# A change to a kernel

A Trainium2 kernel in raw Bass. Each change is traced through the code before it is run; then its result is given, and at the end why.

## The inputs

From the reference program:

~~~python
kernel_name = 'mk_flamingo_gated_d2_seqx_r8_d89b05'
~~~

The reference program's inputs, by name, type and shape:

~~~text
x: float32 [16, 64, 256]
ctx_2048: float32 [16, 64, 256]
mask_BxS2_ik0: int32 [16, 64]
g_xattn: float32 [2]
g_ffn: float32 [2]
L0_xattn_Wq: float32 [256, 256]
L0_xattn_bq: float32 [256]
L0_xattn_Wk: float32 [256, 256]
L0_xattn_bk: float32 [256]
L0_xattn_Wv: float32 [256, 256]
L0_xattn_bv: float32 [256]
L0_xattn_Wo: float32 [256, 256]
L0_xattn_bo: float32 [256]
L0_xattn_ln_gamma: float32 [256]
L0_xattn_ln_beta: float32 [256]
L0_xattn_residual_scale: float32 []
L0_ffn_rw1: float32 [256, 128]
L0_ffn_rw2: float32 [128, 8]
L0_ffn_w1: float32 [8, 256, 1024]
L0_ffn_b1: float32 [8, 1024]
L0_ffn_w2: float32 [8, 1024, 256]
L0_ffn_b2: float32 [8, 256]
L1_ffn_gate_weight: float32 [64, 256]
L1_ffn_inv_mapping: int32 [8, 8]
L1_ffn_mask_up_W: float32 [8, 256, 8]
L1_ffn_gate_W: float32 [8, 176, 256]
L1_ffn_gate_qa: float32 [8, 8, 8, 256]
L1_ffn_gate_qb: float32 [8, 8, 176, 8]
L1_ffn_gate_scale: float32 [8, 176]
L1_ffn_up_W: float32 [8, 176, 256]
L1_ffn_up_qa: float32 [8, 8, 8, 256]
L1_ffn_up_qb: float32 [8, 8, 176, 8]
L1_ffn_up_scale: float32 [8, 176]
L1_ffn_down_W: float32 [8, 256, 176]
L1_ffn_down_qa: float32 [8, 8, 8, 176]
L1_ffn_down_qb: float32 [8, 8, 256, 8]
L1_ffn_down_scale: float32 [8, 256]
L1_ffn_sh_gate_W: float32 [352, 256]
L1_ffn_sh_up_W: float32 [352, 256]
L1_ffn_sh_down_W: float32 [256, 352]
~~~

## The kernel

This version passes the check below. Parts that the changes do not touch are left out, as marked.

~~~python
from contextlib import ExitStack
import concourse.bass as bass
from concourse import mybir
ALU = mybir.AluOpType
ACT = mybir.ActivationFunctionType
AX = mybir.AxisListType
F32 = mybir.dt.float32
F32R = mybir.dt.float32r
I32 = mybir.dt.int32
ds = bass.ds
P = 128
B, S, D = 16, 64, 256
T = B * S
NT = T // P
KT = D // P
NH, HD = 16, 16
HT = P // HD
HP = NH // 2
VC = HD + 1
E0, I0 = 8, 1024
# ... lines 21 to 25 left out
NSLOT, ST = 15, 256
XW = D + 2
CG, CB = 4, 3
NS = 2
KR = K1 * R1
CH = 512
NCH = T // CH
TC = CH // P
# ... lines 34 to 37 left out
CLIP = 50.0
QSCALE = 1.0 / float(HD) ** 0.5
RES_MAX = 0.3
WX, WL, WD, WA, WN = 0, 1024, 1408, 1920, 2176
SD, SN = 3 * P * KT, 3 * P * KT + 2 * D
UB = 64
# ... lines 44 to 49 stand in the diff
    def __call__(self, instruction):
        instruction.then_inc(self.sem, 1)
        self.n += 1
    def wait(self):
        self.engine.wait_ge(self.sem, self.base + self.n)
def apart(engine, turns):
    engine.sem_inc(turns, 1)
def each(ap, n):
    p, a = ap.shape
    return ap.unsqueeze(2).broadcast_to([p, a, n])
def rows(ap, n):
    p, a = ap.shape
    return ap.unsqueeze(1).broadcast_to([p, n, a])
def build(nc, x_in, ctxT_in, ctxTt_in, ctx2_in, mask_in, gx_in, gf_in, wq_in, wk_in, wv_in, wo_in, bqk_in,
          rows_in, rs_in, rw1_in, rw2_in, w1_in, b1_in, w2_in, b2_in, gw_in, inv_in, mu_in, wf_in, sc_in,
          ws_in, out):
    with ExitStack() as ctx:
        psum = [ctx.enter_context(nc.psum_tensor(f"bank{i}", [P, 512], F32)) for i in range(8)]
        def buf(name, shape, dt=F32, where=ctx):
            return where.enter_context(nc.sbuf_tensor(name, shape, dt))
        def sem(name):
            return ctx.enter_context(nc.semaphore(name))
        x = buf("x", [P, NT, D])
# ... lines 73 to 78 stand in the diff
        var = buf("var", [P, NT])
        mhalf = buf("mhalf", [P, NT])
        raw = buf("raw", [P, 2 * 2048])
# ... lines 82 to 90 left out
        ones = buf("ones", [P, P], F32)
        cnt = buf("cnt", [P, 2, E0], F32)
        actv = buf("actv", [P, 2, E0], F32)
# ... lines 94 to 99 stand in the diff
        turns = sem("turns")
        xg = nc.dram_tensor("moe_rows", (NSLOT * ST, XW), F32).ap()
# ... lines 102 to 119 stand in the diff
            rows_ready, turned = sem("norm_rows_ready"), sem("norm_turned")
            def __init__(self, hn, norms, turns):
                self.hn, self.halves, self.tiles = hn, 2 * norms, NT * turns
            def tile_statistics(self, v, tiles, src):
                for t in tiles:
                    v(nc.vector.bn_stats(stats[:, t, :], src[:, t, :]))
            def statistics(self, dve, v, scale2=None, src=None, before=None, stats_done=False):
                src = x if src is None else src
                for half in range(2):
                    tiles = slice(half * NT // 2, (half + 1) * NT // 2)
# ... lines 130 to 140 left out
                    else:
                        nc.vector.tensor_scalar(var[:, tiles], mv[:, tiles, 1], scale2, EPS, ALU.mult,
                                                ALU.add).then_inc(self.var_ready, 1)
# ... lines 144 to 149 left out
            def normalise(self, dve, src=None):
                src = x if src is None else src
                for t in range(NT):
                    if t % (NT // 2) == 0:
                        dve.wait_ge(self.rstd_ready, self.halves + t // (NT // 2) + 1)
                    nc.vector.tensor_scalar(self.hn[:, t, :], src[:, t, :], mv[:, t, 0:1], rstd[:, t:t + 1],
                                            ALU.subtract, ALU.mult).then_inc(self.rows_ready, 1)
# ... lines 157 to 173 left out
        hn = hx[:, 0, :, 0:D]
# ... lines 175 to 199 left out
        def const_row(pe, w2c, e):
            pe.wait_ge(ce_in[e % CB], 16 * (e // CB + 1))
            for m in range(C0):
                at = 32 * (m % CG)
                last = nc.tensor.matmul(psum[7][at:at + E0, 0:D], gb[:, e * C0 + m, :],
                                        w2c[e % CB][:, m * D:(m + 1) * D], start=(e == 0 and m < CG),
                                        stop=(e == E0 - 1 and m >= C0 - CG))
            last.then_inc(ce_done, 1)
        with ExitStack() as s1:
            def buf1(name, shape, dt=F32):
                return buf(name, shape, dt, s1)
            kT = buf1("kT", [P, KT, T])
            qT = buf1("qT", [P, KT, T])
            oT = buf1("oT", [P, KT, T])
            wo = buf1("wo", [P, KT, D])
            wv = buf1("wv", [P, KT, D])
# ... lines 216 to 228 stand in the diff
            n1 = Norm(hn, 0, 0)
            k_done, q_done, h_ready = sem("k_done"), sem("q_done"), sem("h_ready")
            ld_b1, gb_zero = sem("ld_b1"), sem("gb_zero")
# ... lines 232 to 234 left out
            with ExitStack() as s1a:
                ctxT = buf("ctxT", [P, KT, T], F32, s1a)
                hT = buf("hT", [P, KT, T], F32, s1a)
                wq = buf("wq", [P, KT, D], F32, s1a)
                wk = buf("wk", [P, KT, D], F32, s1a)
                bqk = buf("bqk", [P, 2, KT], F32, s1a)
# ... lines 241 to 244 left out
                b1 = buf("b1", [P, E0 * C0], F32, s1a)
# ... lines 246 to 263 stand in the diff
                        for j in range(1, 3):
                            sp.dma_start(cst[j * E0:(j + 1) * E0, :], b2_in).then_inc(ld["rest"], 16)
                        for h in range(2):
                            sp.dma_start(xg.rearrange("(r h p) d -> h p r d", h=2, p=P)[h],
                                         rows(zrow[:, h, :], NSLOT)).then_inc(xg_zero, 16)
                        sp.dma_start(xacc.rearrange("(r p) d -> p r d", p=P),
# ... lines 270 to 276 stand in the diff
                        nc.gpsimd.memset(gb[:, :, :], 0.0).then_inc(gb_zero, 1)
                        g(nc.gpsimd.memset(zrow[:, :, :], 0.0))
                        g(nc.gpsimd.memset(cst[:, :], 0.0))
                        g.wait()
# ... lines 281 to 286 stand in the diff
                        nc.gpsimd.affine_select(out=ident[:, :], in_=ident[:, :], compare_op=ALU.not_equal, fill=1.0,
                                                base=0, pattern=[[-1, P]], channel_multiplier=1
                                                ).then_inc(const_ready, 1)
                        g(nc.gpsimd.affine_select(out=hmask[:, :], in_=hmask[:, :], compare_op=ALU.is_ge, fill=0.0,
                                                  base=0, pattern=[[-HD, HT]], channel_multiplier=1))
# ... lines 292 to 297 stand in the diff
                            pool.wait_ge(vx_zero, h + 1)
                            nc.gpsimd.memset(vx[h * S:(h + 1) * S, :, :, h * VC + HD:h * VC + HD + 1], 1.0
                                             ).then_inc(vx_zero, 1)
                        pool.wait_ge(vx_zero, 3)
# ... lines 302 to 312 stand in the diff
                        v(nc.vector.tensor_scalar(mcol[:, 0, :], mflt[:, :], 0.5, None, ALU.is_gt))
                        dve.wait_ge(ld["small"], 48)
                        v(nc.vector.tensor_scalar(rs2[:, 0:1], rsr[:, :], 0.0, RES_MAX, ALU.max, ALU.min))
# ... lines 316 to 326 stand in the diff
                                    last = nc.tensor.matmul(psum[4 + m * NCH + c][:, :], wk[:, k, m * P:(m + 1) * P],
# ... lines 328 to 336 stand in the diff
                                for k in range(KT):
                                    last = nc.tensor.matmul(psum[m * NCH + c][:, :], wq[:, k, m * P:(m + 1) * P],
                                                            hT[:, k, c * CH:(c + 1) * CH], start=(k == 0),
                                                            stop=(k == KT - 1))
                                last.then_inc(q_done, 1)
# ... lines 342 to 355 stand in the diff
                            nc.scalar.activation(gb[:, part, e:e + 1].rearrange("p c o -> p (c o)"), b1[:, part],
# ... lines 357 to 373 stand in the diff
                                nc.scalar.activation(qT[:, m, c * CH:(c + 1) * CH], psum[m * NCH + c][:, :],
                                                     ACT.Identity, bias=bqk[:, 0, m:m + 1], scale=QSCALE)
            with ExitStack() as s2:
                cv = buf("cv", [P, XR, KT, P], F32, s2)
                sc = buf("sc", [P, XC, CH], F32, s2)
# ... lines 379 to 381 left out
                cv_in = [sem2(f"cv_in{j}") for j in range(XR)]
                v_done, vx_ready, s_done, sc_ready = sem2("v_done"), sem2("vx_ready"), sem2("s_done"), sem2("sc_ready")
                p_ready, pv_done, rc_ready, o_ready = (sem2("p_ready"), sem2("pv_done"), sem2("rc_ready"),
# ... lines 385 to 387 left out
                with nc.Block() as block:
                    @block.sync
                    def _(sp):
                        with sp.Fori(0, NI) as it:
                            for j in range(XR):
                                sp.wait_ge(v_done, XR * it + j + 1)
# ... lines 394 to 397 left out
                    def _(pool):
# ... lines 399 to 405 stand in the diff
                        pe.sem_inc(s_done, XC)
                        def values(tile):
                            n, s = tile
                            pe.wait_ge(o_copied, n + 1)
                            pe.wait_ge(cv_in[s], 16 * ((n - s) // XR) + 16 if isinstance(n, int)
# ... lines 411 to 413 left out
                                                        start=(k == 0), stop=(k == KT - 1))
# ... lines 415 to 430 stand in the diff
                            pe.wait_ge(o_ready, n + 1)
                            pe.wait_ge(vx_ready, 2 * (2 * n + 2))
                            pe.wait_ge(p_ready, 2 * n + 2 + XC)
# ... lines 434 to 441 left out
                        def turn(tile):
                            n, s = tile
                            pe.wait_ge(o_ready, n + 1 + XR)
# ... lines 445 to 449 left out
                        def step(tile, nxt, _):
# ... lines 451 to 455 left out
                            pe.wait_ge(vx_ready, 4 * (tile[0] + 1))
# ... lines 457 to 466 stand in the diff
                            dve.wait_ge(v_done, n + 1 + XR)
                            dve.wait_ge(pv_done, 2 * n + 2)
                            for g in range(2):
                                bank = psum[s][:, 0:D].rearrange("p (q h d) -> p q h d", h=2, d=HD)
                                own = slice(g * S, (g + 1) * S)
                                for h in range(2):
                                    nc.vector.tensor_tensor(
                                        vx[h * S:(h + 1) * S, 2 * s + g, :, h * VC:h * VC + HD], bank[own, :, h, :],
                                        lrow[own, 0, :].rearrange("p (q h d) -> p q h d", h=2, d=HD)[:, :, h, :],
# ... lines 476 to 485 stand in the diff
                            dve.wait_ge(pv_done, 2 * n + 2 + XC)
                            dve.wait_ge(o_ready, n + 1)
                            heads = psum[6 + s][:, 0:HP * 2 * VC].rearrange("p (h c) -> p h c", c=VC)
# ... lines 489 to 491 left out
                            nc.vector.tensor_tensor(o[:, s, :, :], heads[:, :, 0:HD], each(rc[:, s, :], HD),
                                                    ALU.mult).then_inc(o_ready, 1)
                        def step(tile, nxt, _):
# ... lines 495 to 503 left out
                    def _(act):
                        nc.scalar.preload_act_table(ACT.Exp)
                        act.sem_inc(p_ready, XC)
                        act.sem_inc(pv_done, XC)
                        act.sem_inc(o_turned, XR)
                        act.sem_inc(o_copied, XR)
                        def exponentials(tile):
# ... lines 511 to 517 stand in the diff
                                                     scale=mcol[:, 0, ds(b, 1)]).then_inc(p_ready, 1)
                        def step(tile, nxt, _):
# ... lines 520 to 522 left out
                            act.wait_ge(o_turned, n + 1 + XR)
# ... lines 524 to 529 left out
            with ExitStack() as s3:
                dl = buf("dl", [P, NT, D], F32, s3)
                hT = buf("hT3", [P, KT, T], F32, s3)
# ... lines 533 to 539 stand in the diff
                nd, n2 = Norm(dl, 1, 1), Norm(hn, 2, 1)
                w2x = buf("w2x", [P, 2048], F32, s3)
                w2c.append(w2x[:, :])
                hT_ready, r1_done, rg_ready, lg_done = sem("h3_ready"), sem("r1_done"), sem("rg_ready"), sem("lg_done")
                with nc.Block() as block:
                    @block.sync
                    def _(sp):
                        sp.dma_start(rw1[:, :, :], rw1_in.rearrange("(k p) m -> p k m", p=P)).then_inc(ld3, 16)
                        sp.dma_start(rw2[:, :], rw2_in).then_inc(ld3, 16)
                        for e in range(2, E0):
                            if e >= CB:
                                sp.wait_ge(ce_done, e - CB + 1)
# ... lines 552 to 558 stand in the diff
                        nc.gpsimd.iota(steps[:, :], pattern=[[ST, 4]], base=0, channel_multiplier=0, **exact)
# ... lines 560 to 575 left out
                        nd.power(pool)
# ... lines 577 to 587 stand in the diff
                        n2.transpose(pe)
# ... lines 589 to 595 left out
                        for t in range(NT):
                            if t % TC == 0:
                                pe.wait_ge(rg_ready, t // TC + 1)
# ... lines 599 to 622 stand in the diff
                        v.wait()
                        def onto_stream(half):
                            for t in range(half * NT // 2, (half + 1) * NT // 2):
                                v(nc.vector.scalar_tensor_tensor(x[:, t, :], dl[:, t, :], rstd2[:, t:t + 1],
# ... lines 627 to 637 stand in the diff
                                                 ).then_inc(hT_ready, 1)
                        act.wait_ge(n2.rows_ready, n2.tiles + NT)
                        nc.scalar.activation(nh[:, :, :], hn, ACT.Copy).then_inc(nh_ready, 1)
# ... lines 641 to 644 left out
        with ExitStack() as s4:
# ... lines 646 to 658 left out
            xs_in, b1_sem = [sem4(f"xs_in{s}") for s in range(4)], [sem4(f"b1_in{s}") for s in range(4)]
# ... lines 660 to 671 left out
            with nc.Block() as block:
                @block.sync
                def _(sp):
                    for done in tile_sems:
                        sp.sem_clear(done)
                    def weights(i):
# ... lines 678 to 684 left out
                        else:
                            sp.dma_start(halves(raw1[s], 0), w1[:, :, 0:CH]).then_inc(w1_in_sem[s], 16)
                            sp.dma_start(halves(raw1[s], 1), w1[:, :, CH:2 * CH]).then_inc(w1b_in, 16)
# ... lines 688 to 694 left out
                        sp.dma_start(b1s[:, i % 4, :], b1_in[:, ds(e * C0, C0)]).then_inc(b1_sem[i % 4], 16)
                    def tokens(i):
                        if i >= 4:
                            sp.wait_ge(y_added, 32 * (i - 3))
                        sp.dma_start(xs[:, i % 4, :, :], xg[ST * i:ST * (i + 1), :].rearrange("(t p) d -> p t d", p=P)
                                     ).then_inc(xs_in[i % 4], 16)
                    sp.wait_ge(routing_ready, 1)
                    for i in range(3):
                        weights(i)
                    sp.wait_ge(placed, 16 * 2 * NT)
# ... lines 705 to 710 left out
                def _(pool):
# ... lines 712 to 715 left out
                    for h in range(2):
                        for bound, fill in ((far, -FAR), (lo_b, MASKED)):
                            part = bound[h * S:(h + 1) * S, :]
# ... lines 719 to 728 left out
                    for i in range(NSLOT):
# ... lines 730 to 732 left out
                        for t in range(2):
                            pool.wait_ge(y_ready, 2 * i + t + 1)
                            nc.gpsimd.indirect_dma_start(xacc, bass.IndirectOffsetOnAxis(
                                ap=xs[:, i % 4, t, D:D + 1].bitcast(I32), axis=0), yb[:, i % 2, t, :], None,
# ... lines 737 to 742 stand in the diff
# ... lines 743 to 746 left out
# ... lines 747 to 752 stand in the diff
# ... lines 753 to 760 left out
                    def turn(i):
                        pe.wait_ge(xs_in[i % 4], 16 * (i // 4 + 1))
                        pe.wait_ge(xlo_ready, i - 1)
                        for t in range(2):
                            for k in range(KT):
                                at = k * ST + t * P
# ... lines 767 to 1034 left out
        with ExitStack() as s5:
# ... lines 1036 to 1043 left out
            kx_ready = sem("kx6_ready")
# ... lines 1045 to 1049 left out
            with nc.Block() as block:
                @block.sync
                def _(sp):
                    sp.dma_start(ctxT[:, :, :], ctxT_in.rearrange("(k p) t -> p k t", p=P)).then_inc(ld5, 16)
# ... lines 1054 to 1064 left out
                def _(pool):
                    g = pool_steps
# ... lines 1067 to 1073 stand in the diff
                        last = nc.tensor.transpose(psum[t // TC][:, (t % TC) * P:(t % TC + 1) * P],
                                                   wts[:, t, :], ident[:, :])
# ... lines 1076 to 1116 left out
            with ExitStack() as s6:
# ... lines 1118 to 1125 left out
                cv_in = [sem(f"cv6_in{j}") for j in range(XC)]
                vx_zero, qs_ready, vx_ready = sem("vx6_zero"), sem("qs6_ready"), sem("vx6_ready")
                s_done, s_read, e_ready = sem("s6_done"), sem("s6_read"), sem("e6_ready")
# ... lines 1129 to 1131 left out
                with nc.Block() as block:
                    @block.sync
                    def _(sp):
                        with sp.Fori(0, NI) as it:
                            for j in range(XC):
                                sp.wait_ge(vx_ready, 2 * (XC * it + j + 1))
                                src = ctx2_in[ds(XC * it + j, 1)].rearrange("o s d -> (o s) d")
                                for h in range(2):
                                    sp.dma_start(cv[h * S:(h + 1) * S, j, :], src).then_inc(cv_in[j], 16)
# ... lines 1141 to 1151 stand in the diff
                                                    whi[:, h, WN:WN + SN].bitcast(F32), ALU.subtract
                                                    ).then_inc(ws_ready, 1)
                    @block.tensor
                    def _(pe):
                        pe.sem_inc(s_done, XC)
                        pe.sem_inc(pv_done, XC)
                        def scores(tile, k):
                            n, s = tile
                            if k == 0:
                                pe.wait_ge(kx_ready, KT * (2 * n + 2))
# ... lines 1162 to 1170 left out
                            last.then_inc(s_done, 1)
# ... lines 1172 to 1702 left out
                def wait(engine, name, value):
                    if not isinstance(value, int) or value > 0:
                        engine.wait_ge(q8[name], value)
# ... lines 1706 to 1860 left out
                        def body(prev, i, nxt):
                            if i is not None:
                                n, c = i["n"], i["c"]
                                wait(dve, "qa_done", n + 1)
                                wait(dve, "we_ready", n + 1)
                                nc.vector.tensor_tensor(waf, psum[2][:, :], we[:, c, :], ALU.mult
                                                        ).then_inc(q8["waf_ready"], 1)
                                wait(dve, "wahi_ready", n + 1)
                                nc.vector.tensor_tensor(walo[:, :], waf, wahi[:, :].bitcast(F32), ALU.subtract
                                                        ).then_inc(q8["walo_ready"], 1)
                            if nxt is not None:
                                mix(nxt)
                            if prev is not None:
                                m, cp = prev["n"], prev["c"]
                                wait(dve, "dq_done", m + 1)
                                nc.vector.tensor_tensor(h1f[UB:P, :], psum[7][UB:P, :], we[UB:P, cp, :], ALU.mult
                                                        ).then_inc(q8["wadf_ready"], 1)
                                wait(dve, "wadhi_ready", m + 1)
                                nc.vector.tensor_tensor(h1lo[UB:P, cp, :], h1f[UB:P, :],
                                                        h1hi[UB:P, cp, :].bitcast(F32), ALU.subtract
                                                        ).then_inc(q8["wadlo_ready"], 1)
                            if i is not None:
                                n, c = i["n"], i["c"]
                                wait(dve, "dn_done", TC * (n - 1))
                                wait(dve, "t_done", 3 * n + 2)
                                wait(dve, "sg_ready", 2 * n + 1)
                                wait(dve, "hlo_ready", 2 * n)
                                nc.vector.tensor_tensor(h0f, sg0, psum[5][:, :], ALU.mult
                                                        ).then_inc(q8["hf_ready"], 1)
                            if prev is not None:
                                accumulate(prev, [0])
                            if i is not None:
                                wait(dve, "t_done", 3 * n + 3)
                                wait(dve, "sg_ready", 2 * n + 2)
                                nc.vector.tensor_tensor(h1f[0:IB, :], sg1[:, :], psum[6][UB:UB + IB, :], ALU.mult
                                                        ).then_inc(q8["hf_ready"], 1)
                            if prev is not None:
                                accumulate(prev, range(1, TC))
                            if i is not None:
                                wait(dve, "hhi_ready", 2 * n + 1)
                                nc.vector.tensor_tensor(h0lo[:, c, :], h0f, h0hi[:, c, :].bitcast(F32),
                                                        ALU.subtract).then_inc(q8["hlo_ready"], 1)
                                wait(dve, "hhi_ready", 2 * n + 2)
                                nc.vector.tensor_tensor(h1lo[0:IB, c, :], h1f[0:IB, :],
                                                        h1hi[0:IB, c, :].bitcast(F32), ALU.subtract
                                                        ).then_inc(q8["hlo_ready"], 1)
# ... lines 1907 to 1926 left out
                        def body(prev, i, nxt):
                            if i is not None:
                                n, c = i["n"], i["c"]
                                wait(act, "we_done", n + 1)
                                wait(act, "wadf_ready", n - 1)
                                nc.scalar.activation(we[:, c, :], psum[3][:, :], ACT.Copy).then_inc(q8["we_ready"], 1)
                                wait(act, "waf_ready", n + 1)
                                nc.scalar.activation(wahi[:, :], waf, ACT.Copy).then_inc(q8["wahi_ready"], 1)
                            if i is not None and i["c"] == 1:
                                high(i, 1)
                            if nxt is not None:
                                mix(nxt)
                            if prev is not None:
                                m, cp = prev["n"], prev["c"]
                                wait(act, "wadf_ready", m + 1)
                                nc.scalar.activation(h1hi[UB:P, cp, :], h1f[UB:P, :], ACT.Copy
                                                     ).then_inc(q8["wadhi_ready"], 1)
                            if i is not None:
                                n, c = i["n"], i["c"]
                                wait(act, "t_done", 3 * n + 1)
                                wait(act, "hf_ready", 2 * n)
                                nc.scalar.activation(sg0, psum[4][:, :], ACT.Silu).then_inc(q8["sg_ready"], 1)
                                wait(act, "t_done", 3 * n + 3)
                                nc.scalar.activation(sg1[:, :], psum[6][0:IB, :], ACT.Silu).then_inc(q8["sg_ready"], 1)
                                wait(act, "hf_ready", 2 * n + 1)
                                nc.scalar.activation(h0hi[:, c, :], h0f, ACT.Copy).then_inc(q8["hhi_ready"], 1)
                                wait(act, "hf_ready", 2 * n + 2)
                                nc.scalar.activation(h1hi[0:IB, c, :], h1f[0:IB, :], ACT.Copy
                                                     ).then_inc(q8["hhi_ready"], 1)
                                if c == 0:
                                    high(i, 0)
# ... lines 1958 to 1993 left out
        n, _, c = a.shape
# ... lines 1995 to 1998 left out
        rest = np.concatenate([a[:, P:], gap, tail], axis=1)
# ... lines 2000 to 2035 left out
~~~

## The check

Each version is built for the chip and then run in the instruction-level simulator with its race detector on. The run must end, and the outputs must be finite and agree with the reference within bounds. A version can fail by a data race, a semaphore race, a deadlock, NaN or inf, wrong values, a read of memory that it has not written, or a refusal by the build. The simulator fills memory that was never written with NaN and refuses most reads of bytes that still belong to an earlier tile.

## Change 1, to the kernel above

~~~diff
--- before.py
+++ after.py
@@ -44,6 +44,7 @@
 NSC = 3 * P + D
 MS = 3 * K1
 XC, XR = 4, 2
+NR = P // 32
 class Steps:
     def __init__(self, engine, sem, base=0):
         self.engine, self.sem, self.base, self.n = engine, sem, base, 0
@@ -73,6 +74,7 @@
         ident = buf("ident", [P, P])
         hmask = buf("hmask", [P, HT])
         tg = buf("tg", [P, 4])
+        pmask = buf("pmask", [P, 6])
         stats = buf("stats", [P, NT, 6])
         mv = buf("mv", [P, NT, 2])
         rstd = buf("rstd", [P, NT])
@@ -94,6 +96,7 @@
         const3 = sem("const3")
         ex_ready, lm_ready, cnt_ready, cnt_done = sem("ex_ready"), sem("lm_ready"), sem("cnt_ready"), sem("cnt_done")
         ce_done, ce_copied, nh_ready = sem("ce_done"), sem("ce_copied"), sem("nh_ready")
+        nmr_ready = sem("nmr_ready")
         ce_in = [sem(f"ce_in{j}") for j in range(CB)]
         runs_ready, rank_done, pos_ready = sem("runs_ready"), sem("rank_done"), sem("pos_ready")
         dve_steps, pool_steps = Steps(nc.vector, sem("dve_step")), Steps(nc.gpsimd, sem("pool_step"))
@@ -102,18 +105,22 @@
         xacc = nc.dram_tensor("moe_sum", (T + ST, D), F32).ap()
         xg_zero, routing_ready = sem("xg_zero"), sem("routing_ready")
         y_added = sem("y_added")
-        def split_keys(pool, keysT, kx, kx_ready, b, j):
+        def split_keys(pool, keysT, kx, kx_ready, b, j, mask):
             for k in range(KT):
                 keys = keysT[:, k, ds(b * S, S)]
-                nc.gpsimd.tensor_tensor(kx[:, j, k, :, :], rows(keys, HT), each(hmask[:, :], S), ALU.mult
+                nc.gpsimd.tensor_tensor(kx[:, j, k, :, :], rows(keys, mask.shape[1]), each(mask, S), ALU.mult
                                         ).then_inc(kx_ready, 1)
-        def over_tiles(engine, step):
+        def over_tiles(engine, step, unrolled=False):
             def body(it, last):
                 for s in range(XR):
                     after = [(XR * it + s + d, (s + d) % XR) for d in range(3)]
                     step(*(None if last and s + d >= XR else after[d] for d in range(3)))
-            with engine.Fori(0, NT // XR - 1) as it:
-                body(it, False)
+            if unrolled:
+                for it in range(NT // XR - 1):
+                    body(it, False)
+            else:
+                with engine.Fori(0, NT // XR - 1) as it:
+                    body(it, False)
             body(NT // XR - 1, True)
         class Norm:
             var_ready, rstd_ready = sem("norm_var_ready"), sem("norm_rstd_ready")
@@ -216,13 +223,15 @@
             lrow = buf1("lrow", [P, 4, D])
             mcol = buf1("mcol", [P, 2, B])
             rs2 = buf1("rs2", [P, 2])
+            gm = buf1("gm", [P, 2, D])
+            nmr = buf1("nmr", [P, NT // 2])
             zrow = buf1("zrow", [P, 2, XW])
             w2c = [raw[:, 0:2048], raw[:, 2048:4096]]
-            kx = buf1("kx", [P, XC, KT, HT, S])
+            kx = buf1("kx", [P, XC, KT, 2, S])
             kx_ready = sem("kx_ready")
             vx = buf1("vx", [P, XC, HP, 2 * VC])
             vx_zero = sem("vx_zero")
-            ld = {n: sem(f"ld_{n}") for n in ("wk", "wqk", "rest", "small", "mask")}
+            ld = {n: sem(f"ld_{n}") for n in ("wk", "wq", "rest", "small", "mask", "rows")}
             ld_x, ld_ctx = [sem(f"ld_x{h}") for h in range(2)], [sem(f"ld_ctx{h}") for h in range(2)]
             const_ready, cst_zero = sem("const_ready"), sem("cst_zero")
             act_step = sem("act_step1")
@@ -246,18 +255,17 @@
                 with nc.Block() as block:
                     @block.sync
                     def _(sp):
-                        sp.dma_start(wk[:, :, :], wk_in.rearrange("(k p) d -> p k d", p=P)).then_inc(ld["wk"], 16)
                         for h in range(2):
                             sp.dma_start(x[:, h * 4:h * 4 + 4, :],
                                          x_in.rearrange("(t p) d -> p t d", p=P)[:, h * 4:h * 4 + 4, :]
                                          ).then_inc(ld_x[h], 16)
-                        sp.dma_start(wq[:, :, :], wq_in.rearrange("(k p) d -> p k d", p=P)).then_inc(ld["wqk"], 16)
                         sp.dma_start(rsr[:, :], rs_in.partition_broadcast(P)).then_inc(ld["small"], 16)
                         sp.dma_start(g4[:, 0:2], gx_in.partition_broadcast(P)).then_inc(ld["small"], 16)
                         sp.dma_start(g4[:, 2:4], gf_in.partition_broadcast(P)).then_inc(ld["small"], 16)
+                        sp.dma_start(wq[:, :, :], wq_in.rearrange("(k p) d -> p k d", p=P)).then_inc(ld["wq"], 16)
+                        sp.dma_start(lrow[:, :, :], rows_in.partition_broadcast(P)).then_inc(ld["rows"], 16)
                         sp.dma_start(wv[:, :, :], wv_in.rearrange("(k p) d -> p k d", p=P)).then_inc(ld["rest"], 16)
                         sp.dma_start(wo[:, :, :], wo_in.rearrange("(k p) d -> p k d", p=P)).then_inc(ld["rest"], 16)
-                        sp.dma_start(lrow[:, :, :], rows_in.partition_broadcast(P)).then_inc(ld["rest"], 16)
                         for h in range(2):
                             sp.dma_start(mraw[h * S:(h + 1) * S, :], mask_in).then_inc(ld["mask"], 16)
                         sp.wait_ge(cst_zero, 1)
@@ -270,7 +278,7 @@
                                      rows(zrow[:, 0, 0:D], (T + ST) // P)).then_inc(xg_zero, 16)
                         for e in range(2):
                             load_w2(sp, e)
-                        sp.wait_ge(ld["rest"], 80)
+                        sp.wait_ge(ld["rest"], 64)
                     @block.gpsimd
                     def _(pool):
                         g = pool_steps
@@ -281,6 +289,7 @@
                         nc.gpsimd.iota(zrow[:, :, D:D + 1].rearrange("p h o -> p (h o)").bitcast(I32),
                                        pattern=[[P, 2]], base=T, channel_multiplier=1).then_inc(cst_zero, 1)
                         nc.gpsimd.memset(mhalf[:, :], -0.5)
+                        nc.gpsimd.memset(ones[:, :], 1.0)
                         g(nc.gpsimd.memset(ident[:, :], 0.0))
                         g(nc.gpsimd.memset(hmask[:, :], 1.0))
                         g.wait()
@@ -292,6 +301,10 @@
                         g.wait()
                         g(nc.gpsimd.affine_select(out=hmask[:, :], in_=hmask[:, :], compare_op=ALU.is_ge, fill=0.0,
                                                   base=HD - 1, pattern=[[HD, HT]], channel_multiplier=-1))
+                        g.wait()
+                        g(nc.gpsimd.tensor_tensor(pmask[:, 0:4], hmask[:, 0:4], hmask[:, 4:8], ALU.add))
+                        g.wait()
+                        g(nc.gpsimd.tensor_tensor(pmask[:, 4:6], pmask[:, 0:2], pmask[:, 2:4], ALU.add))
                         n1.power(pool)
                         nc.gpsimd.memset(vx[:, :, :, :], 0.0).then_inc(vx_zero, 1)
                         for h in range(2):
@@ -302,11 +315,12 @@
                         g.wait()
                         pool.wait_ge(act_step, 2 + KT)
                         for j in range(XC):
-                            split_keys(pool, kT, kx, kx_ready, j, j)
+                            split_keys(pool, kT, kx, kx_ready, j, j, pmask[:, 4:6])
                     @block.vector
                     def _(dve):
                         v = dve_steps
                         n1.statistics(dve, v, before=lambda half: dve.wait_ge(ld_x[half], 16))
+                        n1.normalise(dve)
                         dve.wait_ge(ld["mask"], 32)
                         v(nc.vector.tensor_copy(mflt[:, :], mraw[:, :]))
                         v.wait()
@@ -316,11 +330,16 @@
                         v.wait()
                         v(nc.vector.tensor_scalar(mcol[:, 1, :], mcol[:, 0, :], -1.0, CLIP, ALU.add, ALU.mult))
                         v(nc.vector.tensor_tensor(rs2[:, 1:2], rs2[:, 0:1], rs2[:, 0:1], ALU.mult))
-                        n1.normalise(dve)
+                        dve.wait_ge(ld["rows"], 16)
+                        dve.wait_ge(act_step, 1)
+                        v(nc.vector.tensor_scalar(gm[:, :, :], lrow[:, 2:4, :], tg[:, 0:1], None, ALU.mult))
+                        v.wait()
+                        dve.wait_ge(n1.rows_ready, n1.tiles + NT)
+                        v(nc.vector.tensor_tensor(x[:, :, :], x[:, :, :], rows(gm[:, 1, :], NT), ALU.add))
                     @block.tensor
                     def _(pe):
                         pe.wait_ge(ld["wk"], 16)
-                        for c in range(NCH):
+                        def keys(c):
                             pe.wait_ge(ld_ctx[c], 16)
                             for m in range(KT):
                                 for k in range(KT):
@@ -328,9 +347,11 @@
                                                             ctxT[:, k, c * CH:(c + 1) * CH], start=(k == 0),
                                                             stop=(k == KT - 1))
                                 last.then_inc(k_done, 1)
+                        keys(0)
                         pe.wait_ge(const_ready, 1)
                         n1.transpose(pe)
-                        pe.wait_ge(ld["wqk"], 32)
+                        keys(1)
+                        pe.wait_ge(ld["wq"], 16)
                         pe.wait_ge(h_ready, 4)
                         for m in range(KT):
                             for c in range(NCH):
@@ -342,14 +363,15 @@
                     @block.scalar
                     def _(act):
                         a = Steps(act, act_step)
+                        act.dma_start(b1[:, :], b1_in).then_inc(ld_b1, 16)
+                        act.dma_start(bqk[:, :, :], bqk_in.rearrange("p (j k) -> p j k", j=2)
+                                      ).then_inc(ld_b1, 16)
+                        act.dma_start(wk[:, :, :], wk_in.rearrange("(k p) d -> p k d", p=P)).then_inc(ld["wk"], 16)
                         for c in range(NCH):
                             cols = slice(c * CH, (c + 1) * CH)
                             act.dma_start(ctxT[:, :, cols], ctxT_in.rearrange("(k p) t -> p k t", p=P)[:, :, cols]
                                           ).then_inc(ld_ctx[c], 16)
-                        act.dma_start(bqk[:, :, :], bqk_in.rearrange("p (j k) -> p j k", j=2)
-                                      ).then_inc(ld["wqk"], 16)
-                        act.dma_start(b1[:, :], b1_in).then_inc(ld_b1, 16)
-                        act.wait_ge(ld_b1, 16)
+                        act.wait_ge(ld_b1, 32)
                         act.wait_ge(gb_zero, 1)
                         for e in range(E0):
                             part = slice(e * C0, (e + 1) * C0)
@@ -357,17 +379,18 @@
                                                  ACT.Gelu)
                         act.wait_ge(ld["small"], 48)
                         a(nc.scalar.activation(tg[:, :], g4[:, :], ACT.Tanh))
-                        act.wait_ge(ld["wqk"], 32)
                         a(nc.scalar.mul(bqk[:, 0, :], bqk[:, 0, :], QSCALE))
                         a.wait()
-                        for c in range(NCH):
+                        def keys(c):
                             for m in range(KT):
                                 act.wait_ge(k_done, c * KT + m + 1)
                                 a(nc.scalar.activation(kT[:, m, c * CH:(c + 1) * CH], psum[4 + m * NCH + c][:, :],
                                                        ACT.Identity, bias=bqk[:, 1, m:m + 1]))
+                        keys(0)
                         for j in range(4):
                             nc.scalar.activation(hT[:, :, 2 * P * j:2 * P * (j + 1)], n1.turned_bank(act, j),
                                                  ACT.Copy).then_inc(h_ready, 1)
+                        keys(1)
                         for m in range(KT):
                             for c in range(NCH):
                                 act.wait_ge(q_done, m * NCH + c + 1)
@@ -399,7 +422,7 @@
                         with pool.Fori(1, NI) as it:
                             for j in range(XC):
                                 pool.wait_ge(s_done, XC * it + j + 1)
-                                split_keys(pool, kT, kx, kx_ready, XC * it + j, j)
+                                split_keys(pool, kT, kx, kx_ready, XC * it + j, j, pmask[:, 4:6])
                     @block.tensor
                     def _(pe):
                         pe.sem_inc(v_done, XR)
@@ -415,16 +438,17 @@
                             last.then_inc(v_done, 1)
                         def scores(tile):
                             n, s = tile
+                            pe.wait_ge(sc_ready, NR * n + NR * XR)
                             for h in range(2):
                                 j = 2 * s + h
                                 pe.wait_ge(kx_ready, KT * (2 * n + h + 1))
-                                pe.wait_ge(sc_ready, 2 * n + h + 1)
-                                for hp in range(HP):
-                                    k, q = hp // (HP // KT), 2 * (hp % (HP // KT))
-                                    last = nc.tensor.matmul(psum[2 + j][:, hp * S:(hp + 1) * S],
-                                                            kx[:, j, k, q:q + 2, :],
-                                                            qT[:, k, ds((2 * n + h) * S, S)],
-                                                            start=True, stop=True)
+                                for k in range(KT):
+                                    at = (h * KT + k) * S
+                                    for r in range(NR):
+                                        own = slice(32 * r, 32 * r + 32)
+                                        last = nc.tensor.matmul(psum[2 + r][:, at:at + S], kx[own, j, k, :, :],
+                                                                qT[own, k, ds((2 * n + h) * S, S)],
+                                                                start=True, stop=True)
                                 last.then_inc(s_done, 1)
                         def product(tile):
                             n, s = tile
@@ -457,10 +481,10 @@
                             turn(tile)
                         scores((0, 0))
                         values((0, 0))
-                        over_tiles(pe, step)
+                        over_tiles(pe, step, unrolled=True)
                     @block.vector
                     def _(dve):
-                        dve.sem_inc(sc_ready, XC)
+                        dve.sem_inc(sc_ready, NR * XR)
                         dve.sem_inc(o_ready, XR)
                         def values(tile):
                             n, s = tile
@@ -476,10 +500,13 @@
                                         ALU.add).then_inc(vx_ready, 1)
                         def clip(tile):
                             n, s = tile
-                            for h in range(2):
-                                dve.wait_ge(s_done, 2 * n + h + 1 + XC)
-                                dve.wait_ge(p_ready, 2 * n + h + 1)
-                                nc.vector.tensor_scalar(sc[:, 2 * s + h, :], psum[2 + 2 * s + h][:, :], CLIP, -CLIP,
+                            dve.wait_ge(s_done, 2 * n + 2 + XC)
+                            dve.wait_ge(p_ready, 2 * n + 2)
+                            pair = sc[:, 2 * s:2 * s + 2, :].rearrange("p j (k r q) -> p j k r q", k=KT, r=NR)
+                            for r in range(NR):
+                                part = psum[2 + r][:, 0:2 * KT * S]
+                                nc.vector.tensor_scalar(pair[:, :, :, r, :],
+                                                        part.rearrange("p (j k q) -> p j k q", j=2, k=KT), CLIP, -CLIP,
                                                         ALU.min, ALU.max).then_inc(sc_ready, 1)
                         def divide(tile):
                             n, s = tile
@@ -511,7 +538,7 @@
                             n, s = tile
                             for h in range(2):
                                 b, j = 2 * n + h, 2 * s + h
-                                act.wait_ge(sc_ready, b + 1 + XC)
+                                act.wait_ge(sc_ready, NR * (n + 1) + NR * XR)
                                 act.wait_ge(pv_done, b + 1)
                                 apart(act, turns)
                                 nc.scalar.activation(pt[:, j, :], sc[:, j, :], ACT.Exp, bias=mcol[:, 1, ds(b, 1)],
@@ -533,7 +560,6 @@
                 rw1 = buf("rw1", [P, KT, P], F32, s3)
                 rw2 = buf("rw2", [P, E0], F32, s3)
                 rg = buf("rg", [P, T], F32, s3)
-                gm = buf("gm", [P, 2, D], F32, s3)
                 rstd2 = buf("rstd2", [P, NT], F32, s3)
                 ld3 = sem("ld_router")
                 wo_done = sem("wo_done")
@@ -552,7 +578,6 @@
                             load_w2(sp, e)
                     @block.gpsimd
                     def _(pool):
-                        nc.gpsimd.memset(ones[:, :], 1.0)
                         exact = dict(allow_small_or_imprecise_dtypes=True)
                         nc.gpsimd.memset(runs[:, :, :, :], 0.0)
                         nc.gpsimd.iota(rev[:, :], pattern=[[-1, E0]], base=E0, channel_multiplier=0, **exact)
@@ -577,11 +602,14 @@
                         n2.power(pool)
                     @block.tensor
                     def _(pe):
+                        for j in range(NT // 2):
+                            nc.tensor.matmul(psum[j][:, :], ones[0:1, :], rows(lrow[0:1, 1, :], 2), start=True,
+                                             stop=False)
                         for t in range(NT):
                             for k in range(KT):
                                 last = nc.tensor.matmul(psum[t // 2][:, (t % 2) * D:(t % 2 + 1) * D],
-                                                        oT[:, k, t * P:(t + 1) * P], wo[:, k, :], start=(k == 0),
-                                                        stop=(k == KT - 1))
+                                                        oT[:, k, t * P:(t + 1) * P], wo[:, k, :], start=False,
+                                                        stop=(t % 2 == 1 and k == KT - 1))
                             last.then_inc(wo_done, 1)
                         for e in range(E0 - 2):
                             const_row(pe, w2c, e)
@@ -599,24 +627,17 @@
                             last = nc.tensor.matmul(psum[6][:, t * E0:(t + 1) * E0], rg[:, t * P:(t + 1) * P],
                                                     rw2[:, :], start=True, stop=True)
                         last.then_inc(lg_done, 1)
-                        for e in range(E0 - 2, E0):
-                            const_row(pe, w2c, e)
                     @block.vector
                     def _(dve):
                         v = dve_steps
-                        v(nc.vector.tensor_scalar(gm[:, :, :], lrow[:, 2:4, :], tg[:, 0:1], None, ALU.mult))
-                        v.wait()
-                        v(nc.vector.tensor_tensor(x[:, :, :], x[:, :, :], rows(gm[:, 1, :], NT), ALU.add))
-                        for j in range(NT // 2):
-                            dve.wait_ge(wo_done, 2 * j + 2)
-                            v(nc.vector.tensor_tensor(dl[:, 2 * j:2 * j + 2, :],
-                                                      psum[j][:, :].rearrange("p (t d) -> p t d", t=2),
-                                                      rows(lrow[:, 1, :], 2), ALU.add))
-                            v.wait()
-                            nd.tile_statistics(v, range(2 * j, 2 * j + 2), dl)
+                        wide = [psum[t // 2][:, (t % 2) * D:(t % 2 + 1) * D] for t in range(NT)]
+                        for t in range(NT):
+                            if t % 2 == 0:
+                                dve.wait_ge(wo_done, t + 2)
+                            v(nc.vector.bn_stats(stats[:, t, :], wide[t]))
                         nd.statistics(dve, v, scale2=rs2[:, 1:2], stats_done=True)
                         for t in range(NT):
-                            v(nc.vector.scalar_tensor_tensor(dl[:, t, :], dl[:, t, :], mv[:, t, 0:1], gm[:, 0, :],
+                            v(nc.vector.scalar_tensor_tensor(dl[:, t, :], wide[t], mv[:, t, 0:1], gm[:, 0, :],
                                                              ALU.subtract, ALU.mult))
                         dve.wait_ge(nd.rstd_ready, nd.halves + 2)
                         v(nc.vector.tensor_scalar(rstd2[:, :], rstd[:, :], rs2[:, 0:1], None, ALU.mult))
@@ -627,11 +648,22 @@
                                                                  x[:, t, :], ALU.mult, ALU.add))
                             v.wait()
                         n2.statistics(dve, v, before=onto_stream)
-                        n2.normalise(dve)
+                        dve.wait_ge(n2.rstd_ready, n2.halves + 1)
+                        nc.vector.scalar_tensor_tensor(nmr[:, :], mv[:, 0:NT // 2, 0], -1.0, rstd[:, 0:NT // 2],
+                                                       ALU.mult, ALU.mult).then_inc(nmr_ready, 1)
+                        dve.wait_ge(n2.rstd_ready, n2.halves + 2)
+                        dve.wait_ge(n2.rows_ready, n2.tiles + NT // 2)
+                        for t in range(NT // 2, NT):
+                            nc.vector.tensor_scalar(hn[:, t, :], x[:, t, :], mv[:, t, 0:1], rstd[:, t:t + 1],
+                                                    ALU.subtract, ALU.mult).then_inc(n2.rows_ready, 1)
                         dve.wait_ge(nh_ready, 1)
                         nc.vector.tensor_tensor(nl[:, :, :], hn, nh[:, :, :].bitcast(F32), ALU.subtract)
                     @block.scalar
                     def _(act):
+                        act.wait_ge(nmr_ready, 1)
+                        for t in range(NT // 2):
+                            nc.scalar.activation(hn[:, t, :], x[:, t, :], ACT.Identity, bias=nmr[:, t:t + 1],
+                                                 scale=rstd[:, t:t + 1]).then_inc(n2.rows_ready, 1)
                         for j in range(4):
                             cols = slice(2 * P * j, 2 * P * (j + 1))
                             nc.scalar.activation(hT[:, :, cols], n2.turned_bank(act, j), ACT.Copy
@@ -737,6 +769,8 @@
                                 compute_op=ALU.add).then_inc(y_added, 16)
                 @block.tensor
                 def _(pe):
+                    for _ in range(7):
+                        nc.tensor.matmul(psum[0][:, 0:D], ident[:, :], x[:, 0, :], start=True, stop=True)
                     pe.wait_ge(const3, 6)
                     pe.wait_ge(runs_ready, 1)
                     nc.tensor.matmul(psum[4][:, 0:(NT + 1) * E0], ones[:, :],
@@ -747,6 +781,8 @@
                     pe.wait_ge(cnt_ready, 2)
                     nc.tensor.matmul(psum[5][:, 0:2 * E0], ones[:, :], cnt[:, :, :].rearrange("p k e -> p (k e)"),
                                      start=True, stop=True).then_inc(cnt_done, 1)
+                    for e in range(E0 - 2, E0):
+                        const_row(pe, w2c, e)
                     def gather(i):
                         if i == 1:
                             pe.wait_ge(ce_copied, CG)
@@ -1067,7 +1103,7 @@
                     n5.power(pool)
                     pool.wait_ge(ld5, 16)
                     for j in range(2):
-                        split_keys(pool, ctxT, kx, kx_ready, j, j)
+                        split_keys(pool, ctxT, kx, kx_ready, j, j, hmask[:, :])
                 @block.tensor
                 def _(pe):
                     for t in range(NT):
@@ -1141,11 +1177,11 @@
                     @block.gpsimd
                     def _(pool):
                         for j in range(2, XC):
-                            split_keys(pool, ctxT, kx, kx_ready, j, j)
+                            split_keys(pool, ctxT, kx, kx_ready, j, j, hmask[:, :])
                         with pool.Fori(1, NI) as it:
                             for j in range(XC):
                                 pool.wait_ge(s_done, XC * it + 2 * (j // 2) + 2)
-                                split_keys(pool, ctxT, kx, kx_ready, XC * it + j, j)
+                                split_keys(pool, ctxT, kx, kx_ready, XC * it + j, j, hmask[:, :])
                         for h in range(NS):
                             pool.wait_ge(wsh_ready, h + 1)
                             nc.gpsimd.tensor_tensor(wlo[:, h, WN:WN + SN], raw[:, h * SN:(h + 1) * SN],
~~~

### Trace

1. The diff, in order.
 - `NR = P // 32` = 4. New `pmask` [P,6] and `nmr_ready`.
 - `split_keys` takes a mask. `over_tiles` can unroll.
 - In s1: `gm` comes over from s3, `nmr` is new, `kx` shrinks from 8 to 2 masks. The semaphores `wqk` become `wq`, and `rows` is added.
 - Block 1: the order of DMAs, `ones` and `pmask` on pool, `n1.normalise` earlier, `gm` and the add into `x`, keys split in two around the transposes.
 - Block 2: scores by row tile into banks 2 to 5, with new `sc_ready` counts in `scores`, `clip` and `exponentials`.
 - Block 3: the bias as a K=1 matmul, `dl` read from PSUM, half of `n2.normalise` on the scalar engine.
 - s4: seven extra matmuls to `psum[0]`, and `const_row` for e = 6, 7 moved here. s5 and s6 pass `hmask`.

2. Load counts. `ld["rest"]` now gets wv, wo and two `cst` loads: 4 × 16 = 64, which is what sp waits for. `lrow` has its own semaphore, waited at 16 before `gm`. `bqk` joins b1 on `ld_b1`, waited at 32 before both uses. `wk` comes from the scalar queue, and the tensor engine still waits `ld["wk"]` 16. `wq` is waited at 16. Each total waits for every increment of its semaphore, so no partial DMA count is trusted.

3. pmask. hmask[p,h] is 1 where h = p // 16. Adding columns 0:4 and 4:8 gives h mod 4, and the second add gives parity in columns 4:6. Is each read after its write? There is a `g.wait()` before each add, and the later `g.wait()` ahead of `pool.wait_ge(act_step, 2 + KT)` covers the last one. The mask has two columns, matching `kx[:, j, k, :, :]` = [P,2,64].

4. Keys and steps on the scalar engine. `act_step` reads tanh 1, bqk 2, keys(0) 3 and 4. Pool waits 4, and j = 0..3 reads kT columns 0..255, inside chunk 0. The vector engine waits `act_step` 1 for `tg`; tanh is the first counted step. Does the split deadlock? Tensor: keys(0), transposes, keys(1), q. Scalar: keys(0), four hT copies, keys(1), q copies. keys(1) on the tensor side has no wait on the scalar engine. The key banks are 4, 6 for c=0 and 5, 7 for c=1, so keys(1) does not overwrite keys(0). No cycle.

5. The early add into `x`. It waits `n1.rows_ready` at 0 + 8, so all eight normalised tiles have read x; `v.wait()` covers gm. `n1.normalise` runs earlier but waits `rstd_ready` itself. Closed.

6. Score geometry. For row group r, partitions 32r..32r+31 hold heads 8k+2r and 8k+2r+1. `kx[own, j, k, :, :]` gives 128 output partitions (parity, key), and head pair is 4k+r. It goes to bank 2+r, column (2h+k)·64. `clip` reads 256 columns as (j k q) and writes `pair[:, :, :, r, :]`, column (4k+r)·64+q of slot j, which equals hp·64 with hp = 4k+r, the old layout. The Trainium skill's PSUM page says different row tiles must not write one bank at once; here r picks the bank, so four row tiles use four banks. Each matmul starts and stops, so cleared bits harm no sum.

7. Score counts. `sc_ready` starts at 8 and gains 4 per tile. `scores` n=0 waits 8; n=1 waits 12 (clip 0 complete); n=7 waits 36 (clips 0..6). `clip` n waits s_done 2n+6: start 4 plus 2(n+1). Its `p_ready` 2n+2, less the initial 4, means exponentials of tiles up to n-2, the last users of slot s. `exponentials` n waits 4(n+1)+8, all four parts. Every reader and writer is ordered.

8. Can the tighter wait, clip n-1 instead of n-2, hang? scores(n+1) needs clip n, which needs scores n and exponentials n-2, which need product n-4. All precede scores(n+1) if it is issued one tile ahead, as `scores((0, 0))` before the loop suggests. The bodies of the steps are left out. No cycle appears in the printed waits. Unrolled, tensor n is an integer, and `values` already handles `isinstance(n, int)`; the trips are it = 0, 1, 2, with n reaching 4+1+1 = 6, then the last body.

9. Bias matmul. `ones[0:1, :]` by `lrow[0:1, 1, :]` repeated twice fills 128 × 512 with start=True. The 16 matmuls per bank pair of halves use start=False, so they add on bits set over the whole bank. `ones` and `lrow` were filled in block 1. `dve.wait_ge(wo_done, t + 2)` at even t covers both tiles of the bank, so no statistics read meets a write there. Each stt has one PSUM input, `wide[t]`; its other tensor `gm` is in SBUF. Legal.

10. Reuse of banks 0..3 by `n2.transpose`. Its rows come after `nmr_ready`, which follows all `wide` reads and the `v.wait()` on the vector engine. Ordered.

11. Split normalise. nmr = -mean·rstd, and Identity(x·rstd + nmr) equals (x-mean)·rstd. The scalar engine raises `rows_ready` from 8 to 12; the vector engine waits n2.tiles+4 = 12 before raising 13..16, so the two incrementers do not mix. `nh` waits 16. rstd[0:4] is visible because the vector engine waited `rstd_ready` 5 first. Closed.

12. `ones` moved: the removed memset carried no increment, so `const3` at 6 is unaffected.

13. `const_row` in s4. e = 6 and 7 use `w2c[0]` and `w2c[1]`, both in `raw`, an outer buffer; `w2x`, which dies with s3, serves e = 2 and 5 only, done in s3. Loads for 6 and 7 wait ce_done 4 and 5, reached in s3 where six rows run; `ce_in` is waited at 48. Bank 7 is next guarded by `pe.wait_ge(ce_copied, CG)`. Does sp's `weights(i)` write `raw` early? Where `raw1` lives, where `gb` is allocated, and who waits `ce_done` are left out. `const_row` names `gb` before s1 opens, which fits an outer buffer. No printed line shows an overlap.

14. Warm-up matmuls read `ident` and x and write `psum[0]`, with later tensor writes in order behind them. Nothing printed reads that bank at the start of s4.

15. Weighing. Every changed count in the printed lines agrees. The riskiest new access is the `const_row` read of `raw` in s4, closed only as far as the `ce_in` wait; an unseen alias with expert weights would make a data race. The riskiest printed access, the shared score banks, is closed by `pe.wait_ge(sc_ready, NR * n + NR * XR)`. The forecast is a pass.

Verdict before the run: it passes the check (chance of passing: 66 in 100).

### Result

The version failed with a data race.

~~~text
RaceCondition: Single-core race (core 0)
WRITE(raw) without proper synchronization with prior op READ(raw) which is PE instruction #427, but this WRITE is only synchronized with PE instructions through #425. The current op is SDMA packets on HWDGE queue of SP (qSPDynamicHW) engines 0,1,2,3,4,5,6,7,8,9,10,11,12,13,14,15 (#34 on engine 0).
Prior Instruction I-1915 :  PE Matmult wait:S[ce_in0]>=48 out=[dt.float32@bank7_set:[[512, 8], [1, 256]]] in=[dt.float32@raw_set:[[4096, 128], [1, 256]], dt.float32@gb_set+384:[[512, 128], [1, 8]]] start_tensor_calc=False stop_tensor_calc=False tile_size=(128, 32) tile_position=(0, 0) 
Current Instruction I-1322 :  SP DMACopy out=[dt.float32@raw_set:[[4096, 128], [1024, 2], [1, 512]], R64[SP_bcreg0_lo:SP_bcreg0_hi]] in=[dt.float32@w1_in_set:R[SP_tmp_1320][[1024, 128], [131072, 2], [1, 512]], R64[SP_bcreg0_lo:SP_bcreg0_hi]] queue=qSPDynamicHW mode=Copy oob_is_err=True cce_op=AluOpType.bypass single_packet=False ant_dge_precooked=True  update:S[w1_in0]+=16
~~~

## Trying a fix

Steps 13 and 15 named this alias and left it open. Prior PE #427 is the e = 6, m = 0 matmul of `const_row`, reading `w2c[0]`; the current SP write of `raw` increments `w1_in0`. The SP wait, `routing_ready` 1, covers PE only through #425. SP needs `ce_done` at `E0`, covering e = 7 too.

~~~diff
--- before.py
+++ after.py
@@ -732,4 +732,5 @@
                                      ).then_inc(xs_in[i % 4], 16)
                     sp.wait_ge(routing_ready, 1)
+                    sp.wait_ge(ce_done, E0)
                     for i in range(3):
                         weights(i)
~~~

`ce_done` rises once per `const_row`: six times in s3 and twice in s4, so 8 is reached only after both late rows have read `raw`. Those rows need `ce_in` loads already issued in s3 and no expert weight, so no cycle shows in printed lines. The left-out copy of bank 7 behind `ce_copied` may lack its own wait on `ce_done`, a second race that this one could have hidden. That leaves moderate risk; a pass is likelier. Chance of passing: 84 in 100.

The patched version passed the check.

The run confirms that no race is left in the simulator; the patched version was not run on a chip. The patch cures the fault and keeps the late rows in s4. It gives up the overlap of the first `weights(i)` loads with those two rows. Returning the two rows to s3 would also mend it, but would undo that part of the change. The worry over a left-out copy of bank 7 was a guess; the passing run shows no such race.

## Why change 1 failed

The rule comes from the message: a write must be synchronised with the earlier read. Before the change, both rows ran in the block of s3, whose end put them ahead of every s4 load. The Trainium skill's PSUM page says that an increment attached to the matmul fires on completion and that matmuls complete in order, so `ce_done` at 8 is proof of the reads. A chip is exposed too: the architecture page calls unsynchronised access to the same memory a real hazard.

The trace in hindsight. Step 13 left the deciding question open. It asked "Does sp's `weights(i)` write `raw` early?", then ended with "No printed line shows an overlap". The name `raw1[s]` beside `w2c = [raw[:, 0:2048], raw[:, 2048:4096]]` already made the alias the question to press. Between `sp.wait_ge(routing_ready, 1)` and `weights(i)` stood no `ce_done` wait, although the moved reads now ran in the same block as those loads.

Step 15 called the access closed "only as far as the `ce_in` wait". That wait orders the loads before the matmuls, and does nothing to hold back the next overwrite. Step 15 named this alias as the riskiest access and still forecast a pass, which was false.

Step 9's "16 matmuls per bank pair of halves" is also wrong: each bank gets 2 tiles × 2 k = 4, and 16 is the total over four banks.

To carry over. When a reader of a reused buffer is moved from one block into a later one, check that every later write of that buffer is ordered after the reader's completion, for example by a wait on its count or by a chain of waits that includes it; the wait that made the data ready does not do this.
